# A change to a kernel

A Trainium2 kernel in raw Bass. Each change is traced through the code before it is run; then its result is given, and at the end why.

## The inputs

The reference program's inputs, by name, type and shape:

~~~text
x: float32 [16, 128, 256]
pos_BxS: int32 [16, 128]
cond_2048: float32 [16, 256]
L0_cond_ln1_w: float32 [256]
L0_cond_ln1_tw: float32 [256, 256]
L0_cond_ln2_w: float32 [256]
L0_cond_ln2_tw: float32 [256, 256]
L0_cond_Wq: float32 [256, 256]
L0_cond_Wk: float32 [32, 256]
L0_cond_Wv: float32 [32, 256]
L0_cond_Wo: float32 [256, 256]
L0_cond_Wg: float32 [1024, 256]
L0_cond_Wu: float32 [1024, 256]
L0_cond_Wd: float32 [256, 1024]
~~~

## The kernel

This version passes the check below. Parts that the changes do not touch are left out, as marked.

~~~python
from contextlib import ExitStack
import numpy as np
import concourse.bass as bass
from concourse import mybir
from concourse.alu_op_type import AluOpType as ALU
ACT = mybir.ActivationFunctionType
AX = mybir.AxisListType
F32, F32R, I32 = mybir.dt.float32, mybir.dt.float32r, mybir.dt.int32
F16, BF16 = mybir.dt.float16, mybir.dt.bfloat16
P = 128
B, S, HID = 16, 128, 256
NQ, HD, INTER = 8, 32, 1024
HALF = HD // 2
EPS = 1e-6
ROPE_BASE = 10000.0
C = HID // P
QKV = (NQ + 2) * HD
G = B // 2
TOK = 2 * S
J = INTER // P
NPAIR = J // 2
HH = NQ // 2
VW = 3 * HD + 1
SCALE = float(HD) ** -0.5
LOG_P = 12 * float(np.log(2.0))
TWO_PI = 2 * np.pi
PI_A = 6.28125
PI_B = float(np.round((TWO_PI - PI_A) * 2.0**20) / 2.0**20)
PI_C = float(np.float32(TWO_PI - PI_A - PI_B))
TRIG_STEPS = 12
W_HIGH = ((0, 1, 2), (3, 4), (5, 6), (7,), (8, 9), (10,), (11,))
W_POOL = ((0, 1, 2), (3, 4))
W_DVE = ((), (5, 6), (7,), (8,), (9,), (10, 11))
TAIL = 4
PIECES = (((0, 0, 0, 2, 1, 2, 4), (2, 1, 1, 1, 1, 1, 4)), ((2, 1, 1, 1, 1, 2, 5), (2, 1, 1, 1, 1, 1, 4)))
ROUND = 1.5 * 2.0**23
PI_MAX = float(np.nextafter(np.float32(np.pi), np.float32(0)))
def layer_kernel(nc, x, xT, pos, inv_freq, ident, condT, tw, ln_w, wqkv, wo, wgu, wd, out):
    with ExitStack() as ctx:
        def sb(name, shape, dt=F32):
            return ctx.enter_context(nc.sbuf_tensor(name, shape, dt))
        def bank(name):
            return ctx.enter_context(nc.psum_tensor(name, [P, 512], F32))
        def sem(name):
            return ctx.enter_context(nc.semaphore(name))
        bank_a = bank("bank_a")
        bank_b = bank("bank_b")
        half_ps = [bank("half0_ps"), bank("half1_ps")]
        mlp_ps = ctx.enter_context(nc.psum_tensor("mlp_ps", [P, 4, 2, TOK], F32))
# ... lines 50 to 53 left out
        tw_sb = sb("tw_sb", [P, 2, C, HID])
        lnw_sb = sb("lnw_sb", [P, 2, C])
        wqkv_sb, wqkv_hi, wqkv_lo = sb("wqkv_sb", [P, C, QKV]), sb("wqkv_hi", [P, C, QKV], F32R), sb("wqkv_lo", [P, C, QKV], F32R)
        wo_sb, wo_hi, wo_lo = sb("wo_sb", [P, C, HID]), sb("wo_hi", [P, C, HID], F32R), sb("wo_lo", [P, C, HID], F32R)
        wgu_sb, wgu_hi, wgu_lo = sb("wgu_sb", [P, C, 2, INTER]), sb("wgu_hi", [P, C, 2, INTER], F32R), sb("wgu_lo", [P, C, 2, INTER], F32R)
        wd_sb, wd_hi, wd_lo = sb("wd_sb", [P, J, HID]), sb("wd_hi", [P, J, HID], F32R), sb("wd_lo", [P, J, HID], F32R)
        ada = sb("ada", [P, 2, C, B])
        cos_t, sin_t = sb("cos_t", [P, B, HD]), sb("sin_t", [P, B, HD])
        minus_half, eps, zeros = sb("minus_half", [P, 1]), sb("eps", [P, 1]), sb("zeros", [P, HD])
        x_sb = sb("x_sb", [P, B, HID])
        xT_sb = sb("xT_sb", [P, B, C, S])
        junk1, junk2 = sb("junk1", [P, HID]), sb("junk2", [P, HID])
        ms1, var1, rstd1 = sb("ms1", [P, 2]), sb("var1", [P, 2]), sb("rstd1", [P, 2])
        ms2, var2, rstd2 = sb("ms2", [P, 2]), sb("var2", [P, 2]), sb("rstd2", [P, 2])
        h_hi, h_lo = sb("h_hi", [P, 2, C, S], F32R), sb("h_lo", [P, 2, C, S], F32R)
        qkv = sb("qkv", [P, NQ + 2, HD])
        rope_c, rope_s, roped = sb("rope_c", [P, NQ + 1, HD]), sb("rope_s", [P, NQ + 1, HD]), sb("roped", [P, NQ + 1, HD])
        q_hl = sb("q_hl", [P, NQ, 2, HD], F32R)
        k_hl = sb("k_hl", [P, 2, 4, HD], F32R)
# ... lines 73 to 78 left out
        turns, angle = trig[:, 0], trig[:, 1]
        ang = junk2[:].rearrange("p (b f) -> p b f", f=HALF)
# ... lines 81 to 88 left out
        ld_xT, ld_x, ld_cond, ld_wqkv, ld_rope, ld_ident = (
            sem(n) for n in ("ld_xT", "ld_x", "ld_cond", "ld_wqkv", "ld_rope", "ld_ident"))
        ld_wo, ld_wgu, ld_wd, stored = sem("ld_wo"), sem("ld_wgu"), sem("ld_wd"), sem("stored")
        ada_mm, ada_done, consts_set, zeros_set, ones_set, trig_step, table_done = (
            sem(n) for n in ("ada_mm", "ada_done", "consts_set", "zeros_set", "ones_set", "trig_step", "table_done"))
        qkv_w_hi, qkv_w_lo, o_w_hi, o_w_lo, mlp_w_hi, mlp_w_lo_pool, mlp_w_lo_dve = (
            sem(n) for n in ("qkv_w_hi", "qkv_w_lo", "o_w_hi", "o_w_lo", "mlp_w_hi", "mlp_w_lo_pool", "mlp_w_lo_dve"))
# ... lines 96 to 110 left out
        def wait(engine, semaphore, count):
            if semaphore in primed:
                engine.wait_ge(semaphore, count + 1)
            elif not (isinstance(count, int) and count <= 0):
                engine.wait_ge(semaphore, count)
        def pick(t):
            return bass.ds(t, 1)
        def schedule(engine, part):
            part(0, None, None, True)
            part(1, 0, None, True)
            with engine.Fori(2, G - 1) as g:
                part(g, g - 1, g - 2, True)
            part(G - 1, G - 2, G - 3, False)
            part(None, G - 1, G - 2, False)
# ... lines 125 to 129 left out
            def load_group(g):
                sp.dma_start(xT_sb[:, bass.ds(2 * g, 2)], xT[:, bass.ds(2 * g, 2)]).then_inc(ld_xT, 16)
                sp.dma_start(x_sb[:, bass.ds(2 * g, 2)], x[:, bass.ds(2 * g, 2)]).then_inc(ld_x, 16)
# ... lines 133 to 150 left out
        def _(pool):
# ... lines 152 to 155 left out
            def rstd1_of(t, s):
                wait(pool, sq1_done, t + 1)
                wait(pool, qkv_done, t - 1)
                nc.gpsimd.tensor_tensor(var1[:, s:s + 1], ms1[:, s:s + 1], eps[:], ALU.add).then_inc(var1_done, 1)
                wait(pool, var1_done, t + 1)
                nc.gpsimd.tensor_tensor(rstd1[:, s:s + 1], var1[:, s:s + 1], minus_half[:], ALU.pow).then_inc(rstd1_done, 1)
            def split_v(t):
                v = qkv[:, NQ + 1, :]
                wait(pool, qkv_done, t + 1)
                wait(pool, ctx_mm, 2 * t)
                nc.gpsimd.tensor_tensor(v_parts[:, 0:HD], v, zeros[:], ALU.add).then_inc(v_step, 1)
                wait(pool, v_step, 3 * t + 1)
                nc.gpsimd.tensor_tensor(v_rest[:], v, v_parts[:, 0:HD], ALU.subtract).then_inc(v_step, 1)
                wait(pool, v_step, 3 * t + 2)
                nc.gpsimd.tensor_tensor(v_parts[:, HD:2 * HD], v_rest[:], zeros[:], ALU.add).then_inc(v_step, 1)
                wait(pool, v_step, 3 * t + 3)
                nc.gpsimd.tensor_tensor(v_parts[:, 2 * HD:3 * HD], v_rest[:], v_parts[:, HD:2 * HD],
                                        ALU.subtract).then_inc(v_done, 1)
            def rope_sum(t):
                wait(pool, rope_step, 3 * t + 2)
                wait(pool, q_hi_done, t)
                wait(pool, k_hi_done, t)
                nc.gpsimd.tensor_tensor(roped[:], rope_c[:], rope_s[:], ALU.add).then_inc(rope_step, 1)
            def qk_low(t):
                wait(pool, q_hi_done, t + 1)
                nc.gpsimd.tensor_tensor(q_hl[:, :, 1], roped[:, 0:NQ], q_hl[:, :, 0].bitcast(F32), ALU.subtract).then_inc(q_lo_done, 1)
                wait(pool, k_hi_done, t + 1)
                nc.gpsimd.tensor_tensor(k_hl[:, 1], roped[:, NQ:NQ + 1].broadcast_to([P, 4, HD]), k_hl[:, 0].bitcast(F32),
                                        ALU.subtract).then_inc(k_lo_done, 1)
            def rstd2_of(t, s):
                wait(pool, sq2_done, t + 1)
                wait(pool, x2n_done, t - 1)
                nc.gpsimd.tensor_tensor(var2[:, s:s + 1], ms2[:, s:s + 1], eps[:], ALU.add).then_inc(var2_done, 1)
                wait(pool, var2_done, t + 1)
                nc.gpsimd.tensor_tensor(rstd2[:, s:s + 1], var2[:, s:s + 1], minus_half[:], ALU.pow).then_inc(rstd2_done, 1)
            def low_of_pair(m, q):
                wait(pool, m_hi_done, NPAIR * m + q + 1)
                nc.gpsimd.tensor_tensor(m_lo[:, 2 * q:2 * q + 2], act_m[:, q % 2], m_hi[:, 2 * q:2 * q + 2].bitcast(F32),
                                        ALU.subtract).then_inc(m_lo_done, 1)
            def weight_low(pieces):
                for i in pieces:
                    wide, hi, lo = mlp_w[i]
                    pool.wait_ge(mlp_w_hi, i + 1)
                    nc.gpsimd.tensor_tensor(lo, wide, hi.bitcast(F32), ALU.subtract).then_inc(mlp_w_lo_pool, 1)
            def part(g, m, tail, more):
                if g is None:
                    for q in range(NPAIR):
                        low_of_pair(m, q)
                    return
                for s in range(2):
                    t = 2 * g + s
                    if more or s == 0:
                        qk_low(t + 1)
                    if m is None and s == 0:
                        weight_low(W_POOL[1])
                    if m is not None and s == 1:
                        low_of_pair(m, 1)
                    if more:
                        rstd1_of(t + 2, s)
                    if more or s == 0:
                        split_v(t + 1)
                    if m is not None and s == 1:
                        low_of_pair(m, 2)
                    rstd2_of(t, s)
                    if m is not None and s == 0:
                        low_of_pair(m, 0)
                    if m is not None and s == 1:
                        low_of_pair(m, 3)
                    if more:
                        rope_sum(t + 2)
            pool.wait_ge(consts_set, 3)
            rstd1_of(0, 0)
            rstd1_of(1, 1)
# ... lines 229 to 235 left out
        def _(act):
            act.dma_start(pos_sb[:], pos).then_inc(ld_rope, 16)
            act.dma_start(freq_sb[:], inv_freq).then_inc(ld_rope, 16)
            act.dma_start(lnw_sb[:], ln_w).then_inc(ld_cond, 16)
            act.dma_start(wqkv_sb[:], wqkv).then_inc(ld_wqkv, 16)
            act.dma_start(wo_sb[:], wo).then_inc(ld_wo, 16)
            def square1(t, s, loaded):
                wait(act, ld_x, 16 * loaded)
                wait(act, sq1_done, t)
                wait(act, rstd1_done, t - 1)
                nc.scalar.activation(junk1[:], x_sb[:, pick(t)], ACT.Square, scale=HID ** -0.5,
                                     accum_out=ms1[:, s:s + 1]).then_inc(sq1_done, 1)
            def norm1_high(t, s, loaded):
                wait(act, ld_xT, 16 * loaded)
                wait(act, ada_done, 1)
                wait(act, qkv_mm, t - 1)
                for c in range(C):
                    hi = nc.scalar.activation(h_hi[:, s, c], xT_sb[:, pick(t), c], ACT.Copy, scale=ada[:, 0, c, pick(t)])
                hi.then_inc(h_hi_done, 1)
            def qkv_out(t, s):
                wait(act, qkv_mm, t + 1)
                wait(act, rstd1_done, t + 1)
                wait(act, rope_step, 3 * t)
                wait(act, v_done, t)
                nc.scalar.activation(qkv[:], bank_a[:, 0:QKV].rearrange("p (h d) -> p h d", d=HD), ACT.Copy,
                                     scale=rstd1[:, s:s + 1]).then_inc(qkv_done, 1)
            def qk_high(t):
                wait(act, rope_step, 3 * t + 3)
                wait(act, q_turned, t)
                nc.scalar.activation(q_hl[:, :, 0], roped[:, 0:NQ], ACT.Copy).then_inc(q_hi_done, 1)
                wait(act, k_turned, t)
                nc.scalar.activation(k_hl[:, 0], roped[:, NQ:NQ + 1].broadcast_to([P, 4, HD]), ACT.Copy).then_inc(k_hi_done, 1)
            def k_out(t):
                wait(act, k_turned, t + 1)
                wait(act, scores_mm, 2 * t)
                for i in range(2):
                    rows = slice(64 * i, 64 * i + 64)
                    k = nc.scalar.activation(k_bd[rows, :, i], bank_a[rows, 0:2 * S].rearrange("p (l t) -> p l t", l=2), ACT.Copy)
                k.then_inc(k_ready, 1)
            def q_out(t):
                wait(act, q_turned, t + 1)
                nc.scalar.activation(q_st[:], bank_b[:].rearrange("p (h t) -> p h t", t=S), ACT.Copy).then_inc(q_ready, 1)
            def exps(t, i):
                wait(act, shift_done, 2 * t + i + 1)
                wait(act, p_turned, 2 * (t - 1) + i + 1)
                for h in range(HH * i, HH * i + HH):
                    e = nc.scalar.activation(probs[:, h], half_ps[i][:, (h % HH) * S:(h % HH + 1) * S], ACT.Exp,
                                             scale=SCALE, bias=shift[:, h:h + 1])
                e.then_inc(exp_done, 1)
            def p_high(t, i):
                wait(act, p_turned, 2 * t + i + 1)
                wait(act, ctx_mm, 2 * (t - 1) + i + 1)
                nc.scalar.activation(pT_hi[:, HH * i:HH * i + HH], (bank_b, bank_a)[i][:].rearrange("p (h t) -> p h t", t=S),
                                     ACT.Copy).then_inc(p_hi_done, 1)
            def c_high(t):
                wait(act, c_turned, t + 1)
                wait(act, wo_mm, t)
                nc.scalar.activation(cT_hi[:], bank_a[:, 0:HID].rearrange("p (c t) -> p c t", t=S), ACT.Copy).then_inc(c_hi_done, 1)
            def square2(t, s):
                wait(act, x2_done, t + 1)
                wait(act, sq2_done, t)
                wait(act, rstd2_done, t - 1)
                nc.scalar.activation(junk2[:], x_sb[:, pick(t)], ACT.Square, scale=HID ** -0.5,
                                     accum_out=ms2[:, s:s + 1]).then_inc(sq2_done, 1)
            def norm2_high(t):
                wait(act, x2_turned, t + 1)
                for c in range(C):
                    hi = nc.scalar.activation(h2_hi[:, pick(t), c], mlp_ps[:, 3, 0, c * S:(c + 1) * S].unsqueeze(1), ACT.Copy,
                                              scale=ada[:, 1, c, pick(t)])
                hi.then_inc(h2_hi_done, 1)
            def weight_high(pieces):
                for i in pieces:
                    wide, hi, lo = mlp_w[i]
                    act.wait_ge(*((ld_wgu, 16) if i < len(halves) else (ld_wd, 16)))
                    nc.scalar.activation(hi, wide, ACT.Copy).then_inc(mlp_w_hi, 1)
            def tanh_of_pair(m, q):
                wait(act, gu_mm, NPAIR * m + q + 1)
                wait(act, gate_done, NPAIR * m + q)
                k = 2 * (q % 2)
                nc.scalar.activation(th, mlp_ps[:, k:k + 2, 0], ACT.Tanh, scale=0.5).then_inc(tanh_done, 1)
            def high_of_pair(m, q):
                wait(act, m_done, NPAIR * m + q + 1)
                wait(act, down_mm, 2 * m)
                nc.scalar.activation(m_hi[:, 2 * q:2 * q + 2], act_m[:, q % 2], ACT.Copy).then_inc(m_hi_done, 1)
            def part(g, m, tail, more):
                if g is None:
                    norm2_high(B - 1)
                    for q in range(NPAIR):
                        tanh_of_pair(m, q)
                        high_of_pair(m, q)
                    return
                for s in range(2):
                    t = 2 * g + s
                    mid = more or s == 0
                    p_high(t, 0)
                    p_high(t, 1)
                    if mid:
                        qk_high(t + 1)
                    if not (isinstance(t, int) and t == 0):
                        norm2_high(t - 1)
                    if m is not None and s == 1:
                        high_of_pair(m, 1)
                    if more:
                        square1(t + 2, s, g + 2)
                    if m is None:
                        weight_high(W_HIGH[1 + 3 * s])
                    if mid:
                        k_out(t + 1)
                        q_out(t + 1)
                    if m is not None and s == 1:
                        tanh_of_pair(m, 2)
                    c_high(t)
                    if more:
                        norm1_high(t + 2, s, g + 2)
                    if m is None:
                        weight_high(W_HIGH[2 + 3 * s])
                    if m is not None and s == 1:
                        high_of_pair(m, 2)
                    if mid:
                        exps(t + 1, 0)
                    if m is not None and s == 1:
                        tanh_of_pair(m, 3)
                    square2(t, s)
                    if m is not None and s == 0:
                        tanh_of_pair(m, 0)
                    if more:
                        qkv_out(t + 2, s)
                    if mid:
                        exps(t + 1, 1)
                    if m is None:
                        weight_high(W_HIGH[3 + 3 * s])
                    if m is not None and s == 0:
                        high_of_pair(m, 0)
                        tanh_of_pair(m, 1)
                    if m is not None and s == 1:
                        high_of_pair(m, 3)
            act.wait_ge(ld_wqkv, 16)
            nc.scalar.activation(wqkv_hi[:], wqkv_sb[:], ACT.Copy).then_inc(qkv_w_hi, 1)
            square1(0, 0, 1)
            norm1_high(0, 0, 1)
            square1(1, 1, 1)
            norm1_high(1, 1, 1)
            act.wait_ge(trig_step, TRIG_STEPS)
            for i, sign in ((0, -1.0), (1, 1.0)):
                nc.scalar.activation(sin_t[:, :, i * HALF:(i + 1) * HALF], angle[:, 0], ACT.Sin, scale=sign)
                table = nc.scalar.activation(cos_t[:, :, i * HALF:(i + 1) * HALF], angle[:, 1], ACT.Sin)
            table.then_inc(table_done, 1)
            qkv_out(0, 0)
            act.wait_ge(ld_wo, 16)
            nc.scalar.activation(wo_hi[:], wo_sb[:], ACT.Copy).then_inc(o_w_hi, 1)
            qk_high(0)
            act.wait_ge(zeros_set, 1)
            k_out(0)
            q_out(0)
            weight_high(W_HIGH[0])
            exps(0, 0)
            exps(0, 1)
            qkv_out(1, 1)
            schedule(act, part)
        @block.tensor
        def _(pe):
            def three_passes(out_ap, a_hi, a_lo, b_hi, b_lo, first, last):
                nc.tensor.matmul(out_ap, a_hi, b_hi, start=first, stop=False)
                nc.tensor.matmul(out_ap, a_hi, b_lo, start=False, stop=False)
                return nc.tensor.matmul(out_ap, a_lo, b_hi, start=False, stop=last)
            def project_qkv(t, s):
                wait(pe, h_lo_done, t + 1)
                wait(pe, c_lo_done, t - 1)
                for c in range(C):
                    mm = three_passes(bank_a[:, 0:QKV], h_hi[:, s, c], h_lo[:, s, c], wqkv_hi[:, c], wqkv_lo[:, c],
                                      c == 0, c == C - 1)
                mm.then_inc(qkv_mm, 1)
            def turn_qk(t):
                wait(pe, k_lo_done, t + 1)
                wait(pe, p_lo_done, 2 * t)
                for i in range(2):
                    mm = nc.tensor.transpose(bank_a[:, i * S:(i + 1) * S],
                                             k_hl[:, i].rearrange("p r d -> p (r d)").bitcast(F32), ident_sb[:])
                mm.then_inc(k_turned, 1)
                for i in range(NQ // 2):
                    mm = nc.tensor.transpose(bank_b[:, i * S:(i + 1) * S],
                                             q_hl[:, 2 * i:2 * i + 2].rearrange("p h l d -> p (h l d)").bitcast(F32),
                                             ident_sb[:])
                mm.then_inc(q_turned, 1)
            def scores(t):
                wait(pe, k_ready, t + 1)
                wait(pe, q_ready, t + 1)
                for i in range(2):
                    wait(pe, ctx_done, 2 * (t - 1) + i + 1)
                    for a in range(2):
                        for l in range(2):
                            mm = nc.tensor.matmul(half_ps[i][:, a * 2 * S:(a + 1) * 2 * S], q_st[:, 2 * i + a],
                                                  k_bd[:, l].rearrange("p h t -> p (h t)"), start=(l == 0), stop=(l == 1))
                    mm.then_inc(scores_mm, 1)
            def turn_probs(t, last):
                for i in range(2):
                    wait(pe, exp_done, 2 * t + i + 1)
                    if i == 0:
                        wait(pe, x2_done, t)
                    elif not last:
                        wait(pe, qkv_done, t + 2)
                    for h in range(HH):
                        mm = nc.tensor.transpose((bank_b, bank_a)[i][:, h * S:(h + 1) * S], probs[:, HH * i + h], ident_sb[:])
                    mm.then_inc(p_turned, 1)
            def context(t):
                wait(pe, v_done, t + 1)
                for i in range(2):
                    wait(pe, p_lo_done, 2 * t + i + 1)
                    for h in range(HH):
                        for k, part_of_p in enumerate((pT_hi, pT_lo)):
                            mm = nc.tensor.matmul(half_ps[i][:, h * VW:(h + 1) * VW], part_of_p[:, HH * i + h], v_parts[:],
                                                  start=(k == 0), stop=(k == 1))
                    mm.then_inc(ctx_mm, 1)
            def turn_context(t, mid):
                wait(pe, ctx_done, 2 * t + 2)
                if mid:
                    wait(pe, k_ready, t + 2)
                for c in range(C):
                    mm = nc.tensor.transpose(bank_a[:, c * S:(c + 1) * S],
                                             ctx_n[:, HH * c:HH * c + HH].rearrange("p h d -> p (h d)"), ident_sb[:])
                mm.then_inc(c_turned, 1)
            def project_out(t, mid):
                wait(pe, c_lo_done, t + 1)
                if mid:
                    wait(pe, q_ready, t + 2)
                for c in range(C):
                    mm = three_passes(bank_b[:, 0:HID], cT_hi[:, c], cT_lo[:, c], wo_hi[:, c], wo_lo[:, c], c == 0, c == C - 1)
                mm.then_inc(wo_mm, 1)
            def turn_x2(t, s, pairs):
                wait(pe, x2n_done, t + 1)
                if pairs is not None:
                    wait(pe, m_done, pairs)
                for c in range(C):
                    mm = nc.tensor.transpose(mlp_ps[:, 3, 0, c * S:(c + 1) * S], x2n[:, s, c * P:(c + 1) * P], ident_sb[:])
                mm.then_inc(x2_turned, 1)
            def mlp_piece(m, i, turned):
                if i < 2 * J:
                    j, which = divmod(i, 2)
                    q = j // 2
                    if i == 0:
                        wait(pe, h2_lo_done, 2 * m + 2)
                        wait(pe, y_done, 2 * m - 1)
                    elif i == 2:
                        wait(pe, y_done, 2 * m)
                    elif i % 4 == 0:
                        wait(pe, m_done, NPAIR * m + q - 1)
                    if i == 14 and turned:
                        wait(pe, h2_lo_done, 2 * m + 3)
                    ps = mlp_ps[:, 2 * (q % 2) + j % 2, which].rearrange("p (b t) -> p b t", t=S)
                    for c in range(C):
                        cols = slice(j * P, (j + 1) * P)
                        mm = three_passes(ps, wgu_hi[:, c, which, cols], wgu_lo[:, c, which, cols],
                                          h2_hi[:, bass.ds(2 * m, 2), c], h2_lo[:, bass.ds(2 * m, 2), c], c == 0, c == C - 1)
                    if i % 4 == 3:
                        mm.then_inc(gu_mm, 1)
                else:
                    s, k = ((0, 0), (0, 1), (0, 2), (1, 0), (1, 1), (0, 3), (1, 2), (1, 3))[i - 2 * J]
                    if s == 0 and k == 0:
                        wait(pe, m_done, NPAIR * m + 3)
                    if s == 0:
                        wait(pe, m_lo_done, NPAIR * m + k + 1)
                    for j in (2 * k, 2 * k + 1):
                        tokens = slice(s * S, (s + 1) * S)
                        mm = three_passes(mlp_ps[:, s, 0], m_hi[:, j, tokens], m_lo[:, j, tokens],
                                          wd_hi[:, j], wd_lo[:, j], j == 0, j == J - 1)
                    if k == 3:
                        mm.then_inc(down_mm, 1)
            def part(g, m, tail, more):
                pieces = [(tail, i) for i in range(24 - TAIL, 24) if tail is not None]
                pieces += [(m, i) for i in range(24 if g is None else 24 - TAIL) if m is not None]
                pieces = iter(pieces)
                counts = PIECES[tail is not None]
                def mlp(n):
                    for _ in range(n):
                        which = next(pieces, None)
                        if which is not None:
                            mlp_piece(*which, g is not None)
                if g is None:
                    mlp(2)
                    turn_x2(B - 1, 1, NPAIR * (tail + 1))
                    mlp(26)
                    return
                for s in range(2):
                    n = iter(counts[s])
                    t = 2 * g + s
                    mid = more or s == 0
                    turn_probs(t, not mid)
                    mlp(next(n))
                    if s == 1:
                        turn_x2(t - 1, 0, None if m is None else NPAIR * m + 2)
                    elif not (isinstance(t, int) and t == 0):
                        turn_x2(t - 1, 1, None if tail is None else NPAIR * (tail + 1))
                    context(t)
                    mlp(next(n))
                    if mid:
                        turn_qk(t + 1)
                    mlp(next(n))
                    turn_context(t, mid)
                    mlp(next(n))
                    if mid:
                        scores(t + 1)
                    if m is None and s == 0:
                        pe.wait_ge(o_w_lo, 1)
                    mlp(next(n))
                    project_out(t, mid)
                    mlp(next(n))
                    if more:
                        project_qkv(t + 2, s)
                    mlp(next(n))
                if m is None:
                    pe.wait_ge(mlp_w_lo_pool, sum(map(len, W_POOL)))
                    pe.wait_ge(mlp_w_lo_dve, sum(map(len, W_DVE)))
            pe.wait_ge(ld_cond, 48)
            for n in range(2):
                for c in range(C):
                    for k in range(C):
                        mm = nc.tensor.matmul(half_ps[0][:, (C * n + c) * B:(C * n + c + 1) * B], tw_sb[:, n, k, c * P:(c + 1) * P],
                                              cond_sb[:, k], start=(k == 0), stop=(k == C - 1))
            mm.then_inc(ada_mm, 1)
            pe.wait_ge(qkv_w_lo, 1)
            project_qkv(0, 0)
            pe.wait_ge(ld_ident, 16)
            turn_qk(0)
            scores(0)
            project_qkv(1, 1)
            schedule(pe, part)
        @block.vector
        def _(dve):
            def norm1_low(t, s):
                wait(dve, h_hi_done, t + 1)
                for c in range(C):
                    lo = nc.vector.scalar_tensor_tensor(h_lo[:, s, c], xT_sb[:, pick(t), c].rearrange("p o t -> p (o t)"),
                                                        ada[:, 0, c, pick(t)], h_hi[:, s, c].bitcast(F32), ALU.mult, ALU.subtract)
                lo.then_inc(h_lo_done, 1)
            def rope(t):
                wait(dve, qkv_done, t + 1)
                wait(dve, rope_step, 3 * t)
                nc.vector.tensor_tensor(rope_c[:], qkv[:, 0:NQ + 1], cos_t[:, pick(t)].broadcast_to([P, NQ + 1, HD]),
                                        ALU.mult).then_inc(rope_step, 1)
                for i in range(2):
                    here, there = slice(i * HALF, (i + 1) * HALF), slice((1 - i) * HALF, (2 - i) * HALF)
                    sw = nc.vector.tensor_tensor(rope_s[:, :, here], qkv[:, 0:NQ + 1, there],
                                                 sin_t[:, pick(t), here].broadcast_to([P, NQ + 1, HALF]), ALU.mult)
                sw.then_inc(rope_step, 1)
            def row_max(t, i):
                half = slice(HH * i, HH * i + HH)
                wait(dve, scores_mm, 2 * t + i + 1)
                wait(dve, exp_done, 2 * (t - 1) + i + 1)
                nc.vector.tensor_reduce(smax[:, half], half_ps[i][:].rearrange("p (h t) -> p h t", t=S), AX.X, ALU.max).then_inc(max_done, 1)
                wait(dve, max_done, 2 * t + i + 1)
                nc.vector.tensor_scalar(shift[:, half], smax[:, half], -SCALE, LOG_P, ALU.mult, ALU.add).then_inc(shift_done, 1)
            def p_low(t, i):
                half = slice(HH * i, HH * i + HH)
                wait(dve, p_hi_done, 2 * t + i + 1)
                nc.vector.tensor_tensor(pT_lo[:, half], (bank_b, bank_a)[i][:].rearrange("p (h t) -> p h t", t=S), pT_hi[:, half],
                                        ALU.subtract).then_inc(p_lo_done, 1)
            def context_sums(t, i):
                half = slice(HH * i, HH * i + HH)
                heads_ps = half_ps[i][:, 0:HH * VW].rearrange("p (h w) -> p h w", w=VW)
                wait(dve, ctx_mm, 2 * t + i + 1)
                nc.vector.reciprocal(rden[:, half].unsqueeze(2), heads_ps[:, :, 3 * HD:VW]).then_inc(rden_done, 1)
                nc.vector.tensor_reduce(ctx_sum[:, half], heads_ps[:, :, 0:3 * HD].rearrange("p h (k d) -> p h d k", k=3), AX.X,
                                        ALU.add).then_inc(ctx_summed, 1)
            def normalise(t, i):
                half = slice(HH * i, HH * i + HH)
                wait(dve, rden_done, 2 * t + i + 1)
                wait(dve, ctx_summed, 2 * t + i + 1)
                wait(dve, c_turned, t)
                nc.vector.tensor_tensor(ctx_n[:, half], ctx_sum[:, half], rden[:, half].unsqueeze(2).broadcast_to([P, HH, HD]),
                                        ALU.mult).then_inc(ctx_done, 1)
            def c_low(t):
                wait(dve, c_hi_done, t + 1)
                nc.vector.tensor_tensor(cT_lo[:], bank_a[:, 0:HID].rearrange("p (c t) -> p c t", t=S), cT_hi[:].bitcast(F32),
                                        ALU.subtract).then_inc(c_lo_done, 1)
            def residual(t):
                wait(dve, wo_mm, t + 1)
                nc.vector.tensor_tensor(x_sb[:, pick(t)], x_sb[:, pick(t)], bank_b[:, 0:HID].unsqueeze(1), ALU.add).then_inc(x2_done, 1)
            def norm2(t, s):
                wait(dve, x2_done, t + 1)
                wait(dve, rstd2_done, t + 1)
                wait(dve, x2_turned, t - 1)
                nc.vector.tensor_scalar(x2n[:, s:s + 1], x_sb[:, pick(t)], rstd2[:, s:s + 1], None, ALU.mult).then_inc(x2n_done, 1)
            def norm2_low(t, chunks=range(C)):
                wait(dve, h2_hi_done, t + 1)
                for c in chunks:
                    lo = nc.vector.scalar_tensor_tensor(h2_lo[:, pick(t), c], mlp_ps[:, 3, 0, c * S:(c + 1) * S].unsqueeze(1),
                                                        ada[:, 1, c, pick(t)], h2_hi[:, pick(t), c].bitcast(F32),
                                                        ALU.mult, ALU.subtract)
                if c == C - 1:
                    lo.then_inc(h2_lo_done, 1)
            def weight_low(pieces):
                for i in pieces:
                    wide, hi, lo = mlp_w[i]
                    dve.wait_ge(mlp_w_hi, i + 1)
                    nc.vector.tensor_tensor(lo, wide, hi.bitcast(F32), ALU.subtract).then_inc(mlp_w_lo_dve, 1)
            def gate_pair(m, q):
                silu(m, q)
                gated(m, q)
            def silu(m, q):
                k = 2 * (q % 2)
                wait(dve, tanh_done, NPAIR * m + q + 1)
                wait(dve, m_done, NPAIR * m + q)
                nc.vector.scalar_tensor_tensor(sg, th, 1.0, mlp_ps[:, k:k + 2, 0], ALU.add, ALU.mult).then_inc(gate_done, 1)
            def gated(m, q):
                k = 2 * (q % 2)
                wait(dve, gate_done, NPAIR * m + q + 1)
                wait(dve, m_lo_done, NPAIR * m + q - 1)
                nc.vector.scalar_tensor_tensor(act_m[:, q % 2], sg, 0.5, mlp_ps[:, k:k + 2, 1], ALU.mult, ALU.mult).then_inc(m_done, 1)
            def finish(m, s):
                t = 2 * m + s
                wait(dve, down_mm, t + 1)
                nc.vector.tensor_tensor(x_sb[:, pick(t)], x_sb[:, pick(t)], mlp_ps[:, s, 0].unsqueeze(1), ALU.add).then_inc(y_done, 1)
            def part(g, m, tail, more):
                if g is None:
                    finish(tail, 0)
                    finish(tail, 1)
                    norm2_low(B - 1)
                    for q in range(NPAIR):
                        gate_pair(m, q)
                    finish(m, 0)
                    finish(m, 1)
                    return
                for s in range(2):
                    t = 2 * g + s
                    mid = more or s == 0
                    if m is not None and s == 1:
                        gate_pair(m, 1)
                    p_low(t, 0)
                    p_low(t, 1)
                    later = not (isinstance(t, int) and t == 0)
                    context_sums(t, 0)
                    if tail is not None and s == 0:
                        finish(tail, 0)
                    normalise(t, 0)
                    context_sums(t, 1)
                    if later:
                        norm2_low(t - 1, [0])
                    normalise(t, 1)
                    if later:
                        norm2_low(t - 1, [1])
                    if tail is not None and s == 0:
                        finish(tail, 1)
                    if m is None:
                        weight_low(W_DVE[3 * s])
                    if m is not None and s == 1:
                        silu(m, 2)
                    c_low(t)
                    if m is not None and s == 1:
                        gated(m, 2)
                    if more:
                        norm1_low(t + 2, s)
                    if m is None:
                        weight_low(W_DVE[1 + 3 * s])
                    if mid:
                        row_max(t + 1, 0)
                        row_max(t + 1, 1)
                    residual(t)
                    if m is not None:
                        gate_pair(m, 3 * s)
                    if more:
                        rope(t + 2)
                    norm2(t, s)
                    if m is None:
                        weight_low(W_DVE[2 + 3 * s])
            nc.vector.memset(minus_half[:], -0.5).then_inc(consts_set, 1)
            nc.vector.memset(eps[:], EPS).then_inc(consts_set, 1)
            nc.vector.memset(zeros[:], 0.0).then_inc(consts_set, 1)
            steps = [0]
            def step(ins):
                steps[0] += 1
                ins.then_inc(trig_step, 1)
                dve.wait_ge(trig_step, steps[0])
            dve.wait_ge(ld_rope, 32)
            step(nc.vector.tensor_copy(pos_f[:], pos_sb[:]))
            step(nc.vector.tensor_tensor(ang, pos_f[:].unsqueeze(2).broadcast_to([P, B, HALF]),
                                         freq_sb[:].unsqueeze(1).broadcast_to([P, B, HALF]), ALU.mult))
            step(nc.vector.tensor_scalar(turns[:, 0], ang, 1 / TWO_PI, None, ALU.mult))
            step(nc.vector.tensor_scalar(turns[:, 1], ang, 1 / TWO_PI, 0.25, ALU.mult, ALU.add))
            step(nc.vector.tensor_scalar(turns, turns, ROUND, ROUND, ALU.add, ALU.subtract))
            step(nc.vector.tensor_copy(angle[:, 0], ang))
            step(nc.vector.tensor_copy(angle[:, 1], ang))
            for piece in (PI_A, PI_B, PI_C):
                step(nc.vector.scalar_tensor_tensor(angle, turns, -piece, angle, ALU.mult, ALU.add))
            step(nc.vector.tensor_scalar(angle[:, 1], angle[:, 1], np.pi / 2, None, ALU.add))
            step(nc.vector.tensor_scalar(angle, angle, PI_MAX, -PI_MAX, ALU.min, ALU.max))
            assert steps[0] == TRIG_STEPS
            dve.wait_ge(ld_wqkv, 16)
            dve.wait_ge(qkv_w_hi, 1)
            nc.vector.tensor_tensor(wqkv_lo[:], wqkv_sb[:], wqkv_hi[:].bitcast(F32), ALU.subtract).then_inc(qkv_w_lo, 1)
            dve.wait_ge(ada_mm, 1)
            dve.wait_ge(ld_cond, 48)
            for n in range(2):
                for c in range(C):
                    a = nc.vector.tensor_scalar(ada[:, n, c], half_ps[0][:, (C * n + c) * B:(C * n + c + 1) * B], 1.0,
                                                lnw_sb[:, n, c:c + 1], ALU.add, ALU.mult)
            a.then_inc(ada_done, 1)
            dve.wait_ge(ada_done, 1)
            norm1_low(0, 0)
            norm1_low(1, 1)
            dve.wait_ge(table_done, 1)
            rope(0)
            row_max(0, 0)
            row_max(0, 1)
            dve.wait_ge(ld_wo, 16)
            dve.wait_ge(o_w_hi, 1)
            nc.vector.tensor_tensor(wo_lo[:], wo_sb[:], wo_hi[:].bitcast(F32), ALU.subtract).then_inc(o_w_lo, 1)
            rope(1)
            schedule(dve, part)
def kernel(x, pos_BxS, cond_2048, L0_cond_ln1_w, L0_cond_ln1_tw, L0_cond_ln2_w, L0_cond_ln2_tw, L0_cond_Wq, L0_cond_Wk,
# ... lines 745 to 747 left out
    def rows(a):
        a = np.asarray(a)
        return np.ascontiguousarray(np.moveaxis(a.reshape(-1, P, *a.shape[1:]), 0, 1))
    x = np.asarray(x)
    freq = (1.0 / ROPE_BASE ** (np.arange(0, HD, 2, dtype=np.float32) / HD)).astype(np.float32)
    arrays = {
# ... lines 754 to 756 left out
        "inv_freq": np.tile(freq, (P, 1)),
# ... lines 758 to 767 left out
    args = [nc.dram_tensor(f"in_{n}_dram", a.shape, mybir.dt.from_np(a.dtype), kind="ExternalInput").ap() for n, a in arrays.items()]
    out = nc.dram_tensor("out_dram", (S, B, HID), F32, kind="ExternalOutput").ap()
# ... lines 770 to 773 left out
~~~

## The check

Each version is built for the chip and then run in the instruction-level simulator with its race detector on. The run must end, and the outputs must be finite and agree with the reference within bounds. A version can fail by a data race, a semaphore race, a deadlock, NaN or inf, wrong values, a read of memory that it has not written, or a refusal by the build. The simulator fills memory that was never written with NaN and refuses most reads of bytes that still belong to an earlier tile. The race detector takes semaphore waits and drains, with what follows from them, as order. Queue order serves between TensorE's matmuls and transposes, except in the row-tile case below; on another engine it does not order a compute instruction's write after an earlier compute instruction's read, whatever the distance. It also counts as data races, when nothing orders them, two engines on one PSUM bank and 32-partition quadrant, reads included; two matmuls from different row tiles of one tiling mode into one bank and quadrant; and two Pool instructions in which different Q7 cores both read or both write the same 16 partitions, the cores being counted from each operand's start partition. A wait on an engine's compute instruction covers its earlier compute instructions. Most reads of SBUF or PSUM bytes last written under another tensor's name are refused, padding included.

## Change 1, to the kernel above

~~~diff
--- before.py
+++ after.py
@@ -27,12 +27,13 @@
 PI_A = 6.28125
 PI_B = float(np.round((TWO_PI - PI_A) * 2.0**20) / 2.0**20)
 PI_C = float(np.float32(TWO_PI - PI_A - PI_B))
-TRIG_STEPS = 12
-W_HIGH = ((0, 1, 2), (3, 4), (5, 6), (7,), (8, 9), (10,), (11,))
-W_POOL = ((0, 1, 2), (3, 4))
-W_DVE = ((), (5, 6), (7,), (8,), (9,), (10, 11))
+TRIG_STEPS = 10
+W_HIGH = ((0, 1, 2), (3, 4), (5, 6), (7,), (8, 9), (10, 11), ())
+W_POOL = ((0, 1, 2), (3, 4), (10, 11))
+W_DVE = ((5,), (6,), (7,), (8,), (9,), ())
 TAIL = 4
-PIECES = (((0, 0, 0, 2, 1, 2, 4), (2, 1, 1, 1, 1, 1, 4)), ((2, 1, 1, 1, 1, 2, 5), (2, 1, 1, 1, 1, 1, 4)))
+PIECES = (((0, 0, 0, 0, 2, 1, 2, 4), (0, 2, 1, 1, 1, 1, 1, 4)), ((1, 1, 1, 1, 1, 1, 2, 5), (0, 2, 1, 1, 1, 1, 1, 4)),
+          ((1, 1, 1, 1, 1, 1, 2, 5), (0, 2, 3, 0, 2, 0, 5, 0)))
 ROUND = 1.5 * 2.0**23
 PI_MAX = float(np.nextafter(np.float32(np.pi), np.float32(0)))
 def layer_kernel(nc, x, xT, pos, inv_freq, ident, condT, tw, ln_w, wqkv, wo, wgu, wd, out):
@@ -60,6 +61,7 @@
         ada = sb("ada", [P, 2, C, B])
         cos_t, sin_t = sb("cos_t", [P, B, HD]), sb("sin_t", [P, B, HD])
         minus_half, eps, zeros = sb("minus_half", [P, 1]), sb("eps", [P, 1]), sb("zeros", [P, HD])
+        table_load = sb("table_load", [P, 2])
         x_sb = sb("x_sb", [P, B, HID])
         xT_sb = sb("xT_sb", [P, B, C, S])
         junk1, junk2 = sb("junk1", [P, HID]), sb("junk2", [P, HID])
@@ -214,6 +216,8 @@
                         rstd1_of(t + 2, s)
                     if more or s == 0:
                         split_v(t + 1)
+                    if m is None and s == 1:
+                        weight_low(W_POOL[2])
                     if m is not None and s == 1:
                         low_of_pair(m, 2)
                     rstd2_of(t, s)
@@ -329,9 +333,11 @@
                     mid = more or s == 0
                     p_high(t, 0)
                     p_high(t, 1)
+                    if s == 0 and not (isinstance(t, int) and t == 0):
+                        norm2_high(t - 1)
                     if mid:
                         qk_high(t + 1)
-                    if not (isinstance(t, int) and t == 0):
+                    if s == 1:
                         norm2_high(t - 1)
                     if m is not None and s == 1:
                         high_of_pair(m, 1)
@@ -353,9 +359,11 @@
                         high_of_pair(m, 2)
                     if mid:
                         exps(t + 1, 0)
-                    if m is not None and s == 1:
+                    if m is not None and s == 1 and more:
                         tanh_of_pair(m, 3)
                     square2(t, s)
+                    if not more and s == 1:
+                        tanh_of_pair(m, 3)
                     if m is not None and s == 0:
                         tanh_of_pair(m, 0)
                     if more:
@@ -369,21 +377,24 @@
                         tanh_of_pair(m, 1)
                     if m is not None and s == 1:
                         high_of_pair(m, 3)
+            act.wait_ge(consts_set, 3)
+            nc.scalar.activation(table_load[:, 0:1], eps[:], ACT.Sin)
+            square1(0, 0, 1)
             act.wait_ge(ld_wqkv, 16)
             nc.scalar.activation(wqkv_hi[:], wqkv_sb[:], ACT.Copy).then_inc(qkv_w_hi, 1)
-            square1(0, 0, 1)
             norm1_high(0, 0, 1)
-            square1(1, 1, 1)
-            norm1_high(1, 1, 1)
             act.wait_ge(trig_step, TRIG_STEPS)
             for i, sign in ((0, -1.0), (1, 1.0)):
                 nc.scalar.activation(sin_t[:, :, i * HALF:(i + 1) * HALF], angle[:, 0], ACT.Sin, scale=sign)
                 table = nc.scalar.activation(cos_t[:, :, i * HALF:(i + 1) * HALF], angle[:, 1], ACT.Sin)
             table.then_inc(table_done, 1)
             qkv_out(0, 0)
+            square1(1, 1, 1)
+            norm1_high(1, 1, 1)
             act.wait_ge(ld_wo, 16)
             nc.scalar.activation(wo_hi[:], wo_sb[:], ACT.Copy).then_inc(o_w_hi, 1)
             qk_high(0)
+            nc.scalar.activation(table_load[:, 1:2], eps[:], ACT.Exp)
             act.wait_ge(zeros_set, 1)
             k_out(0)
             q_out(0)
@@ -489,7 +500,7 @@
                     if i % 4 == 3:
                         mm.then_inc(gu_mm, 1)
                 else:
-                    s, k = ((0, 0), (0, 1), (0, 2), (1, 0), (1, 1), (0, 3), (1, 2), (1, 3))[i - 2 * J]
+                    s, k = ((0, 0), (0, 1), (0, 2), (1, 0), (1, 1), (1, 2), (0, 3), (1, 3))[i - 2 * J]
                     if s == 0 and k == 0:
                         wait(pe, m_done, NPAIR * m + 3)
                     if s == 0:
@@ -501,19 +512,17 @@
                     if k == 3:
                         mm.then_inc(down_mm, 1)
             def part(g, m, tail, more):
-                pieces = [(tail, i) for i in range(24 - TAIL, 24) if tail is not None]
-                pieces += [(m, i) for i in range(24 if g is None else 24 - TAIL) if m is not None]
+                pieces = [(tail, i) for i in range(24 - TAIL, 24) if tail is not None and g is not None]
+                pieces += [(m, i) for i in range(24 - TAIL if more else 24) if m is not None]
                 pieces = iter(pieces)
-                counts = PIECES[tail is not None]
+                counts = PIECES[0 if tail is None else 1 if more else 2]
                 def mlp(n):
                     for _ in range(n):
                         which = next(pieces, None)
                         if which is not None:
                             mlp_piece(*which, g is not None)
                 if g is None:
-                    mlp(2)
-                    turn_x2(B - 1, 1, NPAIR * (tail + 1))
-                    mlp(26)
+                    mlp(24)
                     return
                 for s in range(2):
                     n = iter(counts[s])
@@ -521,10 +530,11 @@
                     mid = more or s == 0
                     turn_probs(t, not mid)
                     mlp(next(n))
+                    if s == 0 and not (isinstance(t, int) and t == 0):
+                        turn_x2(t - 1, 1, None if tail is None else NPAIR * (tail + 1))
+                    mlp(next(n))
                     if s == 1:
                         turn_x2(t - 1, 0, None if m is None else NPAIR * m + 2)
-                    elif not (isinstance(t, int) and t == 0):
-                        turn_x2(t - 1, 1, None if tail is None else NPAIR * (tail + 1))
                     context(t)
                     mlp(next(n))
                     if mid:
@@ -542,6 +552,9 @@
                     if more:
                         project_qkv(t + 2, s)
                     mlp(next(n))
+                if not more:
+                    turn_x2(B - 1, 1, NPAIR * (m + 1))
+                    mlp(3)
                 if m is None:
                     pe.wait_ge(mlp_w_lo_pool, sum(map(len, W_POOL)))
                     pe.wait_ge(mlp_w_lo_dve, sum(map(len, W_DVE)))
@@ -551,7 +564,7 @@
                     for k in range(C):
                         mm = nc.tensor.matmul(half_ps[0][:, (C * n + c) * B:(C * n + c + 1) * B], tw_sb[:, n, k, c * P:(c + 1) * P],
                                               cond_sb[:, k], start=(k == 0), stop=(k == C - 1))
-            mm.then_inc(ada_mm, 1)
+                mm.then_inc(ada_mm, 1)
             pe.wait_ge(qkv_w_lo, 1)
             project_qkv(0, 0)
             pe.wait_ge(ld_ident, 16)
@@ -647,9 +660,9 @@
                 nc.vector.tensor_tensor(x_sb[:, pick(t)], x_sb[:, pick(t)], mlp_ps[:, s, 0].unsqueeze(1), ALU.add).then_inc(y_done, 1)
             def part(g, m, tail, more):
                 if g is None:
+                    norm2_low(B - 1)
                     finish(tail, 0)
                     finish(tail, 1)
-                    norm2_low(B - 1)
                     for q in range(NPAIR):
                         gate_pair(m, q)
                     finish(m, 0)
@@ -662,18 +675,18 @@
                         gate_pair(m, 1)
                     p_low(t, 0)
                     p_low(t, 1)
-                    later = not (isinstance(t, int) and t == 0)
+                    if s == 0 and not (isinstance(t, int) and t == 0):
+                        norm2_low(t - 1)
                     context_sums(t, 0)
+                    normalise(t, 0)
+                    context_sums(t, 1)
+                    if s == 1:
+                        norm2_low(t - 1, [0])
+                    normalise(t, 1)
+                    if s == 1:
+                        norm2_low(t - 1, [1])
                     if tail is not None and s == 0:
                         finish(tail, 0)
-                    normalise(t, 0)
-                    context_sums(t, 1)
-                    if later:
-                        norm2_low(t - 1, [0])
-                    normalise(t, 1)
-                    if later:
-                        norm2_low(t - 1, [1])
-                    if tail is not None and s == 0:
                         finish(tail, 1)
                     if m is None:
                         weight_low(W_DVE[3 * s])
@@ -690,11 +703,15 @@
                         row_max(t + 1, 0)
                         row_max(t + 1, 1)
                     residual(t)
-                    if m is not None:
+                    if m is not None and (more or s == 0):
                         gate_pair(m, 3 * s)
+                    if not more and s == 1:
+                        silu(m, 3)
                     if more:
                         rope(t + 2)
                     norm2(t, s)
+                    if not more and s == 1:
+                        gated(m, 3)
                     if m is None:
                         weight_low(W_DVE[2 + 3 * s])
             nc.vector.memset(minus_half[:], -0.5).then_inc(consts_set, 1)
@@ -705,6 +722,12 @@
                 steps[0] += 1
                 ins.then_inc(trig_step, 1)
                 dve.wait_ge(trig_step, steps[0])
+            def ada_of(n):
+                dve.wait_ge(ada_mm, n + 1)
+                for c in range(C):
+                    a = nc.vector.tensor_scalar(ada[:, n, c], half_ps[0][:, (C * n + c) * B:(C * n + c + 1) * B], 1.0,
+                                                lnw_sb[:, n, c:c + 1], ALU.add, ALU.mult)
+                a.then_inc(ada_done, 1)
             dve.wait_ge(ld_rope, 32)
             step(nc.vector.tensor_copy(pos_f[:], pos_sb[:]))
             step(nc.vector.tensor_tensor(ang, pos_f[:].unsqueeze(2).broadcast_to([P, B, HALF]),
@@ -712,25 +735,20 @@
             step(nc.vector.tensor_scalar(turns[:, 0], ang, 1 / TWO_PI, None, ALU.mult))
             step(nc.vector.tensor_scalar(turns[:, 1], ang, 1 / TWO_PI, 0.25, ALU.mult, ALU.add))
             step(nc.vector.tensor_scalar(turns, turns, ROUND, ROUND, ALU.add, ALU.subtract))
-            step(nc.vector.tensor_copy(angle[:, 0], ang))
-            step(nc.vector.tensor_copy(angle[:, 1], ang))
-            for piece in (PI_A, PI_B, PI_C):
-                step(nc.vector.scalar_tensor_tensor(angle, turns, -piece, angle, ALU.mult, ALU.add))
+            step(nc.vector.scalar_tensor_tensor(angle, turns, -PI_A, ang.unsqueeze(1).broadcast_to([P, 2, B, HALF]), ALU.mult, ALU.add))
+            dve.wait_ge(ld_cond, 48)
+            ada_of(0)
+            dve.wait_ge(ld_wqkv, 16)
+            dve.wait_ge(qkv_w_hi, 1)
+            nc.vector.tensor_tensor(wqkv_lo[:], wqkv_sb[:], wqkv_hi[:].bitcast(F32), ALU.subtract).then_inc(qkv_w_lo, 1)
+            step(nc.vector.scalar_tensor_tensor(angle, turns, -PI_B, angle, ALU.mult, ALU.add))
+            dve.wait_ge(ada_done, 1)
+            norm1_low(0, 0)
+            step(nc.vector.scalar_tensor_tensor(angle, turns, -PI_C, angle, ALU.mult, ALU.add))
             step(nc.vector.tensor_scalar(angle[:, 1], angle[:, 1], np.pi / 2, None, ALU.add))
             step(nc.vector.tensor_scalar(angle, angle, PI_MAX, -PI_MAX, ALU.min, ALU.max))
             assert steps[0] == TRIG_STEPS
-            dve.wait_ge(ld_wqkv, 16)
-            dve.wait_ge(qkv_w_hi, 1)
-            nc.vector.tensor_tensor(wqkv_lo[:], wqkv_sb[:], wqkv_hi[:].bitcast(F32), ALU.subtract).then_inc(qkv_w_lo, 1)
-            dve.wait_ge(ada_mm, 1)
-            dve.wait_ge(ld_cond, 48)
-            for n in range(2):
-                for c in range(C):
-                    a = nc.vector.tensor_scalar(ada[:, n, c], half_ps[0][:, (C * n + c) * B:(C * n + c + 1) * B], 1.0,
-                                                lnw_sb[:, n, c:c + 1], ALU.add, ALU.mult)
-            a.then_inc(ada_done, 1)
-            dve.wait_ge(ada_done, 1)
-            norm1_low(0, 0)
+            ada_of(1)
             norm1_low(1, 1)
             dve.wait_ge(table_done, 1)
             rope(0)
~~~

### Trace

1. Hunks in order.
- Constants: `TRIG_STEPS` 10, weight pieces redistributed (10, 11 go to Pool), `PIECES` has three rows of eight counts.
- New SBUF tensor `table_load` [P, 2].
- Pool `part`: `weight_low(W_POOL[2])` at g = 0, s = 1; `mlp_w_hi`, `mlp_w_lo_pool`.
- Scalar `part`: `norm2_high` earlier for s = 0; `tanh_of_pair(m, 3)` after `square2` in the last group.
- Scalar prologue: dummy Sin and Exp into `table_load`; `square1(0)` first, `square1(1)` and `norm1_high(1)` after `qkv_out(0, 0)`.
- Tensor `mlp_piece`: down order swaps (0,3) and (1,2); `mlp_ps` banks 0 and 1.
- Tensor `part`: piece lists, `turn_x2` positions, `turn_x2(B - 1)` moves into the last group.
- Tensor prologue: `mm.then_inc(ada_mm, 1)` indented into `for n`; bank `half_ps[0]`.
- Vector `part`: `norm2_low`, `finish`, `silu` and `gated` reordered.
- Vector prologue: new `ada_of(n)`, two copies removed, `ada_of(0)` early and `ada_of(1)` late; `ada_mm`, `ada_done`, `junk2`.

2. The ada matmuls. `half_ps[0]` is one `bank(...)` tensor, [128, 512] fp32, 2 KiB per partition. The output is `half_ps[0][:, (C * n + c) * B:(C * n + c + 1) * B]` with C = 2 and B = 16.
- n = 0: columns 0:16 and 16:32, four matmuls, then `ada_mm` = 1.
- n = 1: columns 32:48 and 48:64, four matmuls, then `ada_mm` = 2.

All eight write 128 partitions of the same bank. No wait is printed between the two values of n; the only wait in front is `pe.wait_ge(ld_cond, 48)`. In the passing version the single increment sat on the eighth matmul.

3. The reader. `ada_of(0)` runs `dve.wait_ge(ada_mm, 1)` and then two `tensor_scalar` reads of columns 0:16 and 16:32. Question: does anything order these reads against the n = 1 matmuls?
- Forward: VectorE's earlier waits are `ld_rope`, `trig_step` and `ld_cond`, and none follows from a TensorE instruction. `ada_mm` ≥ 1 is the completion of the fourth matmul, which covers matmuls one to four and not five to eight.
- Backward: matmuls five to eight would need a wait that follows `ada_done`, and TensorE's next wait, `pe.wait_ge(qkv_w_lo, 1)`, stands after the loop.

The columns are disjoint, 0:32 against 32:64. The Trainium skill, page "PSUM — Partial Sum Buffer", states that two engines on one bank and quadrant collide even at different addresses, and the check counts that pair as a data race. VectorE reads and TensorE writes meet on all four quadrants of `half_ps[0]` with no order in either direction. The missing order is a property of the printed waits, whatever the timing.

4. Could something earlier stop the run? The trig count: steps are copy, mult, two `turns`, round, `-PI_A`, `-PI_B`, `-PI_C`, add and clamp, which is 10, so `assert steps[0] == TRIG_STEPS` holds. The new `-PI_A` step takes `ang.unsqueeze(1).broadcast_to([P, 2, B, HALF])`, an SBUF operand starting at partition 0, the same shape as `turns[:, 0]` doubled. The declaration of `trig` is left out (partly left out: kernel). `ang` lives in `junk2`, written at step 2 under that name; `square2(0)` overwrites it only after `act.wait_ge(trig_step, TRIG_STEPS)`.

5. `table_load`. `eps` is written by the second memset, and `act.wait_ge(consts_set, 3)` precedes the Sin. The two activations write columns 0 and 1, disjoint bytes that nothing reads. Sin(1e-6) and Exp(1e-6) are finite. The waits on `consts_set` are both for the final value 3.

6. Prologue deadlock? ScalarE: `square1(0)` needs `ld_x`; `wqkv_hi` needs `ld_wqkv`; `norm1_high(0)` needs `ada_done` ≥ 1, which `ada_of(0)` gives after `ada_mm` ≥ 1. VectorE then needs `qkv_w_hi`, given before `norm1_high(0)`, and `norm1_low(0)` needs `h_hi_done` 1, given next. The trig steps finish without further ScalarE work. `qkv_out(0)` needs `rstd1_done` 1, and Pool's `rstd1_of(0, 0)` needs only `square1(0)`. Pool then waits in `rstd1_of(1, 1)` for `square1(1)`, which follows `qkv_out(0)` without needing Pool. `norm1_low(1)` waits for `norm1_high(1)`, which precedes `qk_high(0)`, so `rope(0)` can run. The printed lines form no cycle here; the rest of the Pool prologue is left out.

7. `ada_of(1)`. It waits `ada_mm` ≥ 2, so its reads of columns 32:64 follow all eight matmuls. The next writer of the bank is `scores(0)`, behind `k_ready`, `k_turned`, `k_lo_done`, `k_hi_done` and `rope_step` 3, which follows `rope(0)`, later on VectorE than `ada_of(1)`; a wait on that instruction covers the earlier reads. The write of `ada[:, 1]` is first read by `norm2_high(0)`, behind the same chain. For VectorE's own `norm2_low(0)`, the wait on `h2_hi_done` carries that order back. Closed by those waits.

8. Piece counts. Each s has eight `mlp(next(n))` calls with or without `mid`, matching eight counts.
- Row 0: 9 + 11 = 20 pieces for g = 1.
- Row 1: 13 + 11 = 24, four tail plus twenty.
- Row 2: 13 + 12 + `mlp(3)` = 28, four tail plus twenty-four for g = 7, m = 6.
- The final call has g None, more False: 24 pieces of m = 7.

`PIECES[0 if tail is None else 1 if more else 2]` picks these rows correctly.

9. Weights. `W_HIGH` covers 0 to 11; `W_POOL` has 7 and `W_DVE` 5 pieces, together 0 to 11 once each. Pool's pieces 10 and 11 wait `mlp_w_hi` 11 and 12, given by `W_HIGH[5]` at s = 1 before `exps(2, 0)`; ScalarE's `square2(1)` and Pool's `rstd2_of(1)` come afterwards, so no cycle arises. With `W_HIGH[6]` empty the loop emits nothing.

10. Down order. Tail pieces 20 to 23 are now (1,1), (1,2), (0,3), (1,3). `m_lo_done` for k = 2 was waited at piece 18, (0,2), and for k = 3 at (0,3), still ahead of (1,3). `down_mm` counts s = 0 first, then s = 1, as `finish` expects. With row 1, the tail pieces fall in slots 0 to 3 of s = 0, the last after `turn_qk(t + 1)`. VectorE's `finish(tail, 1)` precedes `c_low(t)`; `turn_qk` needs `k_lo_done` from Pool and `p_lo_done`, neither behind `finish`. Slot 4 holds (m, 0), waiting `y_done` 2m − 1 after `turn_context`, which needs only `normalise(t, 1)`; that resolves.

11. Last group, s = 1. `turn_x2(15, 1, 28)` waits `x2n_done` 16 and `m_done` 28; VectorE issues `silu(6, 3)`, `norm2(15)` and `gated(6, 3)` in that order, with `tanh_of_pair(6, 3)` after `square2(15)`. Thirteen pieces in s = 0 reach (6, 8); twelve more reach (6, 20), none needing `m_lo_done` for k = 3. Piece 22 follows the transpose. The waits can all be met.

12. Weighing. The build-time counts agree, and the main-loop reorderings traced above close. The one fault found is in the prologue: `ada_of(0)` reads `half_ps[0]` after `ada_mm` ≥ 1 while the n = 1 matmuls into the same bank are unordered with it. It is met before any loop work and holds on every schedule, since no wait links the two. The forecast is a data race of the PSUM bank kind.

Verdict before the run: it fails with a data race (chance of passing: 9 in 100).

### Result

The version failed with a data race.

~~~text
PsumBankConflict: PSUM bank conflict (core 0): DVE READ(half0_ps) and the earlier PE WRITE(half0_ps) both use PSUM bank 2, partitions 0-31, and nothing orders them: the earlier instruction is PE instruction #8 and engine DVE is only synchronized with PE instructions through #4.
Prior Instruction I-1162 :  PE Matmult out=[dt.float32@half0_ps_set+48:[[512, 128], [1, 16]]] in=[dt.float32@cond_sb_set+16:[[32, 128], [1, 16]], dt.float32@tw_sb_set+896:[[1024, 128], [1, 128]]] start_tensor_calc=False stop_tensor_calc=True tile_size=(128, 128) tile_position=(0, 0)  update:S[ada_mm]++1
Current Instruction I-2473 : DVE TensorScalarPtr wait:S[ada_mm]>=1 out=[dt.float32@ada_set:[[64, 128], [1, 16]]] in=[dt.float32@half0_ps_set:[[512, 128], [1, 16]], 1, dt.float32@lnw_sb_set:[[4, 128], [1, 1]]] op0=AluOpType.add reverse0=False op1=AluOpType.mult reverse1=False apply_transpose=False is_tensor_scalar_addr=False is_scalar_tensor_tensor=False is_tensor_tensor_scan=False negate_second_output=False 
~~~

## Trying a fix

Step 3 of the trace found this fault. PE instruction #8 is the eighth ada matmul, writing `half0_ps` columns 48:64; the DVE read of columns 0:16 waits `ada_mm` ≥ 1, hence #4. Giving n = 1 its own bank, `half_ps[1]`, keeps `ada_of(0)` early.

~~~diff
--- before.py
+++ after.py
@@ -563,5 +563,5 @@
                 for c in range(C):
                     for k in range(C):
-                        mm = nc.tensor.matmul(half_ps[0][:, (C * n + c) * B:(C * n + c + 1) * B], tw_sb[:, n, k, c * P:(c + 1) * P],
+                        mm = nc.tensor.matmul(half_ps[n][:, (C * n + c) * B:(C * n + c + 1) * B], tw_sb[:, n, k, c * P:(c + 1) * P],
                                               cond_sb[:, k], start=(k == 0), stop=(k == C - 1))
                 mm.then_inc(ada_mm, 1)
@@ -726,5 +726,5 @@
                 dve.wait_ge(ada_mm, n + 1)
                 for c in range(C):
-                    a = nc.vector.tensor_scalar(ada[:, n, c], half_ps[0][:, (C * n + c) * B:(C * n + c + 1) * B], 1.0,
+                    a = nc.vector.tensor_scalar(ada[:, n, c], half_ps[n][:, (C * n + c) * B:(C * n + c + 1) * B], 1.0,
                                                 lnw_sb[:, n, c:c + 1], ALU.add, ALU.mult)
                 a.then_inc(ada_done, 1)
~~~

Matmuls five to eight now leave the bank that `ada_of(0)` reads, and `ada_of(1)` waits `ada_mm` ≥ 2. The next writer of either bank is `scores(0)`, which follows `rope(0)` through `k_ready`, so both reads come first. No count or space changes. The remaining risk is a fault in the reordered main loop that the early stop hid; the printed waits show none. Chance of passing: 88 in 100.

The patched version passed the check.

The pass confirms that separate banks for n = 0 and n = 1 remove the conflict; the patched version was not run on a chip. The patch cures the fault: it adds no wait, keeps `ada_of(0)` early and gives up nothing of the change. No second fault appeared behind the first, as the forecast expected. The reordered hunks passed together; none was tested alone.

## Why change 1 failed

The deciding rule, from the check's text and the Trainium skill, page "PSUM — Partial Sum Buffer", is that two engines must not be unordered on one bank and quadrant, even at disjoint columns. In the passing kernel the matmul and read lines used the same single bank, and the one increment, on the last matmul, protected them.

That page reports that such an overlap on trn2 raises `PSUM_COLLISION` and corrupts reads, so a chip is exposed whenever the two overlap in time; this kernel on a chip: not run.

The trace in hindsight. The forecast before the first run was right, and steps 2 and 3 decided it. One statement in step 10 is too narrow: with `mid` true, `turn_context` also waits `k_ready` t + 2, so it does not need only `normalise(t, 1)`; `k_out(t + 1)` follows `turn_qk(t + 1)` and is not behind `finish`, so the conclusion stands. Step 4 rested on the left-out declaration of `trig`, step 6 on the left-out Pool prologue, step 9 on the left-out piece list `mlp_w`. The patched version differs from the failing one only in the bank of the n = 1 ada products, so its pass settles for the check the trig count, `table_load`, the prologue order, the piece counts, the weight split and the last group. The trace named no second fault.

To carry over. When an increment moves from the last matmul of a loop to an earlier one so that a reader can start sooner, check which PSUM bank and quadrant the remaining matmuls write; disjoint columns of the reader's bank do not separate them.
